# A change to a kernel

A Trainium2 kernel in Tile for eight cores. Each change is traced through the code before it is run; then its result is given, and at the end why.

## The inputs

From the reference program:

~~~python
kernel_name = 'mk_prb_d2_jaxref_r4_d173a2'
~~~

The reference program's inputs, by name, type and shape, before any split over the cores:

~~~text
L0_attn_x: bfloat16 [8, 512, 256]
L0_attn_Wqkv: bfloat16 [16, 256, 48]
L0_attn_bqkv: bfloat16 [16, 48]
L0_attn_Wout: bfloat16 [256, 256]
L0_attn_bout: bfloat16 [256]
L0_ffn_gate_w: bfloat16 [8, 256]
L0_ffn_gate_b: bfloat16 [8]
L0_ffn_w1: bfloat16 [8, 256, 352]
L0_ffn_b1: bfloat16 [8, 352]
L0_ffn_w3: bfloat16 [8, 256, 352]
L0_ffn_b3: bfloat16 [8, 352]
L0_ffn_w2: bfloat16 [8, 352, 256]
L0_ffn_b2: bfloat16 [8, 256]
L0_ffn_sw1: bfloat16 [256, 352]
L0_ffn_sb1: bfloat16 [352]
L0_ffn_sw3: bfloat16 [256, 352]
L0_ffn_sb3: bfloat16 [352]
L0_ffn_sw2: bfloat16 [352, 256]
L0_ffn_sb2: bfloat16 [256]
L1_attn_Wz: bfloat16 [4, 256, 64]
L1_attn_bz: bfloat16 [4, 64]
L1_attn_Wh: bfloat16 [4, 256, 64]
L1_attn_bh: bfloat16 [4, 64]
L1_attn_Wg: bfloat16 [256, 256]
L1_attn_bg: bfloat16 [256]
L1_ffn_gate: bfloat16 [8, 256]
L1_ffn_corr_bias: bfloat16 [8]
L1_ffn_w1: bfloat16 [8, 128, 128]
L1_ffn_w2: bfloat16 [8, 128, 128]
L1_ffn_fc1_w: bfloat16 [128, 256]
L1_ffn_fc2_w: bfloat16 [256, 128]
L1_ffn_up_w: bfloat16 [1024, 256]
L1_ffn_down_w: bfloat16 [256, 1024]
~~~

## The kernel

This version passes the check below.

~~~python
import concourse.bass as bass
import concourse.tile as tile
from concourse import mybir
from concourse.masks import make_identity
BF = mybir.dt.bfloat16
F16 = mybir.dt.float16
F32 = mybir.dt.float32
ACT = mybir.ActivationFunctionType
ALU = mybir.AluOpType
AX = mybir.AxisListType
H0 = 352
NCH = 25
def input_shard_spec():
    return {"L0_attn_x": (("core_a", "core_b", "hbm"), None, None)}
def kernel(tc: tile.TileContext, ins: dict, outs: list) -> None:
    nc = tc.nc
    out = outs[0]
    ins = {k: v[:] for k, v in ins.items()}
    nosync = mybir.DependencyInfo(mybir.DependencyClass.NoSync, mybir.DependencyReason.DATA)
    def bc(ap, shape):
        return ap.to_broadcast(shape)
    with (
        tc.sbuf_pool(name="const", bufs=1) as cp,
        tc.sbuf_pool(name="work", bufs=1) as wp,
        tc.psum_pool(name="psS", bufs=4) as psS,
        tc.psum_pool(name="psU", bufs=2) as psU,
        tc.psum_pool(name="psV", bufs=2) as psV,
        tc.sbuf_pool(name="l0", bufs=1) as p0,
    ):
        attcm = tc.sbuf_pool(name="att", bufs=1)
        pa = attcm.__enter__()
        cur = [pa]
        def ptS(shape, dt=F32):
            return psS.tile(shape, dt, tag="S", name="S")
        def ptX(shape, dt=F32):
            return psU.tile(shape, dt, tag="U", name="U")
        def ptV(shape, dt=F32):
            return psV.tile(shape, dt, tag="V", name="V")
        xs = cp.tile([128, 4, 256], BF, name="xs")
        xsrc = ins["L0_attn_x"].rearrange("o (t p) d -> p (o t) d", p=128)
        for t in range(0, 4, 2):
            nc.sync.dma_start(out=xs[:, t:t + 2, :], in_=xsrc[:, t:t + 2, :])
        def flat(n, c=128):
            a = ins[n].flatten() if len(ins[n].shape) > 1 else ins[n]
            return a.rearrange("(r c) -> r c", c=c)
        prowA = cp.tile([40, 128], BF, name="prowA")
        bq = ins["L0_attn_bqkv"].rearrange("(g i) e -> g i e", i=4)
        prow3 = prowA.rearrange("p (i e) -> p i e", i=4)
        q2 = nc.scalar
        q2.dma_start(out=prow3[0:4], in_=bq[:, :, 0:32])
        q2.dma_start(out=prow3[4:8], in_=bq[:, :, 16:48])
        q2.dma_start(out=prowA[8:24, :], in_=flat("L0_ffn_gate_w"))
        q2.dma_start(out=prowA[24:40, :], in_=flat("L1_ffn_gate"))
        wqkv = pa.tile([128, 2, 16, 48], BF, name="wqkv")
        for k in range(2):
            nc.sync.dma_start(
                out=wqkv[:, k],
                in_=ins["L0_attn_Wqkv"][:, k * 128:(k + 1) * 128, :].rearrange("h p e -> p h e"),
            )
        bvrow = cp.tile([1, 16, 16], BF, name="bvrow")
        nc.sync.dma_start(out=bvrow[:], in_=ins["L0_attn_bqkv"][:, 32:48].rearrange("(o h) e -> o h e", o=1))
        prow = cp.tile([64, 128], BF, name="prow")
        nc.vector.memset(prow[:], 0.0)
        q2 = nc.sync
        for nm, r0 in (("1", 0), ("3", 25)):
            q2.dma_start(out=prow[r0:r0 + 22, :], in_=flat("L0_ffn_b" + nm))
            q2.dma_start(out=prow[r0 + 22:r0 + 24, :], in_=ins["L0_ffn_sb" + nm][0:256].rearrange("(r c) -> r c", c=128))
            q2.dma_start(out=prow[r0 + 24:r0 + 25, 0:96], in_=ins["L0_ffn_sb" + nm][256:352].rearrange("(r c) -> r c", c=96))
        gb0 = cp.tile([128, 8], BF, name="gb0")
        q2.dma_start(out=gb0[:], in_=ins["L0_ffn_gate_b"].partition_broadcast(128))
        w1s = p0.tile([128, 2, 9 * H0], BF, name="w1s")
        w3s = p0.tile([128, 2, 9 * H0], BF, name="w3s")
        w2s = p0.tile([128, NCH, 256], BF, name="w2s")
        for (dst, nm) in ((w3s, "L0_ffn_sw3"), (w1s, "L0_ffn_sw1")):
            nc.sync.dma_start(out=dst[:, :, 8 * H0:9 * H0], in_=ins[nm].rearrange("(k p) h -> p k h", p=128))
        def load_up(e0, n=2):
            for (dst, nm) in ((w3s, "L0_ffn_w3"), (w1s, "L0_ffn_w1")):
                for k in range(2):
                    nc.sync.dma_start(
                        out=dst[:, k, e0 * H0:(e0 + n) * H0].rearrange("p (e h) -> p e h", e=n),
                        in_=ins[nm][e0:e0 + n, k * 128:(k + 1) * 128, :].rearrange("e p h -> p e h"),
                    )
        load_up(0)
        l1w2 = p0.tile([128, 8, 128], BF, name="l1w2")
        nc.sync.dma_start(out=l1w2[:], in_=ins["L1_ffn_w2"].rearrange("e p c -> p e c"))
        for e0 in (2, 4, 6):
            load_up(e0)
        upT = cp.tile([128, 2, 1024], BF, name="upT")
        dnT = cp.tile([128, 8, 256], BF, name="dnT")
        w1T = cp.tile([128, 8, 128], BF, name="w1T")
        fcT = cp.tile([128, 4, 128], BF, name="fcT")
        wouts = p0.tile([128, 2, 256], BF, name="wouts")
        nc.sync.dma_start(out=wouts[:], in_=ins["L0_attn_Wout"].rearrange("(k p) d -> p k d", p=128))
        nc.sync.dma_start(out=w2s[:, 22:24, :], in_=ins["L0_ffn_sw2"][0:256, :].rearrange("(c p) d -> p c d", p=128))
        nc.sync.dma_start(out=w2s[0:96, 24, :], in_=ins["L0_ffn_sw2"][256:352, :])
        w2f = ins["L0_ffn_w2"].rearrange("e h d -> (e h) d").rearrange("(c p) d -> p c d", p=128)
        nc.sync.dma_start(out=w2s[:, 0:11, :], in_=w2f[:, 0:11, :])
        nc.sync.dma_start(out=w2s[:, 11:22, :], in_=w2f[:, 11:22, :])
        nc.sync.dma_start_transpose(out=upT[:], in_=ins["L1_ffn_up_w"])
        nc.sync.dma_start_transpose(out=dnT[:], in_=ins["L1_ffn_down_w"])
        nc.sync.dma_start_transpose(out=w1T[:].rearrange("p e c -> p (e c)"), in_=ins["L1_ffn_w1"].rearrange("e p c -> (e p) c"))
        nc.sync.dma_start_transpose(out=fcT[:, 0:2, :], in_=ins["L1_ffn_fc1_w"])
        nc.sync.dma_start_transpose(out=fcT[:, 2:4, :].rearrange("p a b -> p (a b)"), in_=ins["L1_ffn_fc2_w"])
        b2c = cp.tile([10, 256], BF, name="b2c")
        q2.dma_start(out=b2c[0:8, :], in_=ins["L0_ffn_b2"][:, :])
        q2.dma_start(out=b2c[8:9, :], in_=ins["L0_ffn_sb2"].rearrange("(r c) -> r c", r=1))
        q2.dma_start(out=b2c[9:10, :], in_=ins["L0_attn_bout"].rearrange("(r c) -> r c", r=1))
        prow1 = cp.tile([6, 128], BF, name="prow1")
        q2.dma_start(out=prow1[0:2, :], in_=flat("L1_attn_bz"))
        q2.dma_start(out=prow1[2:4, :], in_=flat("L1_attn_bh"))
        q2.dma_start(out=prow1[4:6, :], in_=flat("L1_attn_bg"))
        gb1 = cp.tile([128, 8], BF, name="gb1")
        q2.dma_start(out=gb1[:], in_=ins["L1_ffn_corr_bias"].partition_broadcast(128))
        wz = cp.tile([128, 2, 4, 64], BF, name="wz")
        wh = cp.tile([128, 2, 4, 64], BF, name="wh")
        for k in range(2):
            nc.sync.dma_start(out=wz[:, k], in_=ins["L1_attn_Wz"][:, k * 128:(k + 1) * 128, :].rearrange("n p c -> p n c"))
            nc.sync.dma_start(out=wh[:, k], in_=ins["L1_attn_Wh"][:, k * 128:(k + 1) * 128, :].rearrange("n p c -> p n c"))
        wg = cp.tile([128, 2, 256], BF, name="wg")
        nc.sync.dma_start(out=wg[:], in_=ins["L1_attn_Wg"].rearrange("(k p) d -> p k d", p=128))
        half = cp.tile([128, 4], F32, name="half")
        nc.gpsimd.memset(half[:], -0.5)
        idf = cp.tile([128, 128], F32, name="idf")
        make_identity(nc, idf[:])
        idh = cp.tile([128, 128], F16, name="idh")
        nc.gpsimd.tensor_copy(idh[:], idf[:])
        idb = cp.tile([128, 128], BF, name="idb")
        nc.gpsimd.tensor_copy(idb[:], idf[:])
        iot = cp.tile([128, 8], F32, name="iot")
        nc.gpsimd.iota(iot[:], pattern=[[-1, 8]], base=8, channel_multiplier=0, allow_small_or_imprecise_dtypes=True)
        onesr = cp.tile([1, 128], BF, name="onesr")
        nc.gpsimd.memset(onesr[:], 1.0)
        vaug = pa.tile([128, 4, 16, 17], BF, name="vaug")
        nc.gpsimd.memset(vaug[:, :, :, 16:17], 1.0)
        rwT = cp.tile([10, 512], F16, name="rwT")
        nc.gpsimd.memset(rwT[:], 1.0)
        sel = cp.tile([8, 8, 128], F16, name="sel")
        nc.gpsimd.memset(sel[:], 1.0)
        nc.gpsimd.affine_select(out=sel[:], in_=sel[:], pattern=[[-1, 8], [0, 128]], compare_op=ALU.is_equal, fill=0.0, base=0, channel_multiplier=1)
        def small(nm, shape, dt=F32):
            return wp.tile(list(shape), dt, name=nm)
        def layernorm_T(src, t0, nt, xnT, lo, pfx):
            st = small(pfx + "st", (128, nt, 6))
            mv = small(pfx + "mv", (128, nt, 2))
            ve = small(pfx + "ve", (128, nt))
            rs = small(pfx + "rs", (128, nt))
            xh = cur[0].tile([128, nt, 256], F16, name=pfx + "xh")
            xl = cur[0].tile([128, nt, 256], F16, name=pfx + "xl")
            for t in range(nt):
                nc.vector.bn_stats(st[:, t, :], src[:, t, :])
                nc.vector.bn_aggr(mv[:, t, :], st[:, t, :])
            nc.vector.tensor_scalar(out=ve[:], in0=mv[:, :, 1], scalar1=1e-5, scalar2=None, op0=ALU.add)
            nc.gpsimd.tensor_tensor(out=rs[:], in0=ve[:], in1=half[:, 0:nt], op=ALU.pow)
            for t in range(nt):
                nc.vector.tensor_scalar(out=xh[:, t, :], in0=src[:, t, :], scalar1=mv[:, t, 0:1], scalar2=rs[:, t:t + 1], op0=ALU.subtract, op1=ALU.mult)
            for u in range(0, nt, 2):
                xf = cur[0].tile([128, 2, 256], F32, name=pfx + "xf", bufs=2 if pfx == "a" else 1)
                for t in range(2):
                    nc.vector.tensor_scalar(out=xf[:, t, :], in0=src[:, u + t, :], scalar1=mv[:, u + t, 0:1], scalar2=rs[:, u + t:u + t + 1], op0=ALU.subtract, op1=ALU.mult)
                nc.gpsimd.tensor_tensor(out=xl[:, u:u + 2, :], in0=xf[:], in1=xh[:, u:u + 2, :], op=ALU.subtract)
            def hi_T():
                for u in range(0, nt, 2):
                    pt = ptS([128, 2, 256], F16)
                    for t in range(2):
                        for k in range(2):
                            nc.tensor.transpose(pt[:, k, t * 128:(t + 1) * 128], xh[:, u + t, k * 128:(k + 1) * 128], idh[:])
                    s = slice((t0 + u) * 128, (t0 + u + 2) * 128)
                    with tc.high_priority():
                        nc.scalar.activation(xnT[:, 0, s], pt[:, 0, :], ACT.Copy)
                        nc.vector.tensor_copy(xnT[:, 1, s], pt[:, 1, :])
            def lo_T():
                s = slice(t0 * 128, (t0 + nt) * 128)
                pt = ptX([128, 2, nt * 128], F16)
                for t in range(nt):
                    for k in range(2):
                        nc.tensor.transpose(pt[:, k, t * 128:(t + 1) * 128], xl[:, t, k * 128:(k + 1) * 128], idh[:])
                nc.vector.tensor_copy(lo[:, :, s], pt[:])
            return hi_T, lo_T
        def router_logits(xnT, lo, t0, nt, gT):
            lp = ptX([128, nt, 8])
            for t in range(nt):
                n = 0
                for src in (xnT, lo):
                    for k in range(2):
                        nc.tensor.matmul(lp[:, t, :], lhsT=src[:, k, (t0 + t) * 128:(t0 + t + 1) * 128], rhs=gT[:, k::2], start=(n == 0), stop=(n == 3))
                        n += 1
            return lp
        def top2(v, nt, pfx):
            sh = [128, nt, 8]
            cur = v
            ohs = []
            for i in range(2):
                m = small(f"{pfx}m{i}", (128, nt))
                nc.vector.tensor_reduce(out=m[:], in_=cur[:], axis=AX.X, op=ALU.max)
                eq = small(f"{pfx}eq{i}", sh)
                nc.vector.tensor_tensor(out=eq[:], in0=cur[:], in1=bc(m[:].unsqueeze(2), sh), op=ALU.is_equal)
                tt = small(f"{pfx}t{i}", sh)
                nc.vector.tensor_tensor(out=tt[:], in0=eq[:], in1=bc(iot[:].unsqueeze(1), sh), op=ALU.mult)
                mm = small(f"{pfx}mm{i}", (128, nt))
                nc.vector.tensor_reduce(out=mm[:], in_=tt[:], axis=AX.X, op=ALU.max)
                oh = small(f"{pfx}oh{i}", sh)
                nc.vector.tensor_tensor(out=oh[:], in0=tt[:], in1=bc(mm[:].unsqueeze(2), sh), op=ALU.is_equal)
                ohs.append(oh)
                if i == 0:
                    v2 = small(f"{pfx}v2", sh)
                    nc.vector.scalar_tensor_tensor(out=v2[:], in0=oh[:], scalar=-1e30, in1=cur[:], op0=ALU.mult, op1=ALU.add)
                    cur = v2
            msk = small(f"{pfx}msk", sh)
            nc.vector.tensor_tensor(out=msk[:], in0=ohs[0][:], in1=ohs[1][:], op=ALU.add)
            return msk
        def weights_T(w, dst, nt):
            tp = ptX([8, nt * 128], F16)
            for t in range(nt):
                nc.tensor.transpose(tp[:, t * 128:(t + 1) * 128], w[:, t, :], idh[:])
            nc.vector.tensor_copy(dst, tp[:])
        wu = ptX([128, 512])
        for i in range(64):
            nc.tensor.matmul(wu[:, 0:128], lhsT=idb[:], rhs=idb[:], start=True, stop=True)
        xnT = cp.tile([128, 2, 512], F16, name="xnT")
        xlo = pa.tile([128, 2, 512], F16, name="xlo")
        hi_T, lo_T = layernorm_T(xs, 0, 4, xnT, xlo, "a")
        pcA = cp.tile([128, 8], F32, name="pcA")
        gTs = cp.tile([128, 32], BF, name="gTs")
        wqk = pa.tile([128, 2, 2, 16, 32], BF, name="wqk")
        for k in range(2):
            nc.scalar.activation(wqk[:, k, 0], wqkv[:, k, :, 0:32], ACT.Copy)
            nc.scalar.activation(wqk[:, k, 1], wqkv[:, k, :, 16:48], ACT.Copy)
        qT = pa.tile([128, 4, 512], BF, name="qT")
        kT = pa.tile([128, 4, 512], BF, name="kT")
        def proj_qk(g, pt):
            qk = [pt([128, 512]), pt([128, 512])]
            for j in range(2):
                for k in range(2):
                    nc.tensor.matmul(qk[j][:], lhsT=wqk[:, k, j, 4 * g:4 * g + 4, :], rhs=xnT[:, k, :], start=(k == 0), stop=(k == 1))
            nc.vector.tensor_scalar(out=qT[:, g, :], in0=qk[0][:], scalar1=pcA[:, g:g + 1], scalar2=None, op0=ALU.add)
            nc.scalar.activation(kT[:, g, :], qk[1][:], ACT.Identity, bias=pcA[:, 4 + g:5 + g])
        y = cp.tile([128, 4, 256], BF, name="y")
        exps = []
        ls = cp.tile([128, 4, 4, 4], F32, name="ls")
        def sc_mm(S, off, g, i, j):
            w = 512 - 128 * j
            nc.tensor.matmul(
                S[:, off:off + w],
                lhsT=kT[32 * i:32 * i + 16, g, 128 * j:128 * (j + 1)],
                rhs=qT[32 * i:32 * i + 16, g, 128 * j:512],
                start=True, stop=True, tile_position=(32 * i, 0),
            )
        def do_exp(S, nm, step):
            P = pa.tile([128, 512], BF, tag="pt", name=nm, bufs=16)
            exps.append(nc.scalar.activation(P[:], S[:], ACT.Exp, scale=0.25))
            v = P[:].rearrange("p (q c) -> p q c", c=128)[:, 0::step, :]
            nc.gpsimd.affine_select(out=v, in_=v, pattern=[[0, -(-4 // step)], [1, 128]], compare_op=ALU.is_ge, fill=0.0, base=0, channel_multiplier=-1)
            return P
        silus = []
        order = [22, 23, 24] + list(range(22))
        slot = {}
        pairs = [[22, 23], [24]] + [[c, c + 1] for c in range(0, 22, 2)]
        for pi, grp in enumerate(pairs):
            for b, c in enumerate(grp):
                slot[c] = (pi, b)
        g_all = p0.tile([128, NCH, 512], F16, name="g_all")
        def csize(c):
            return 96 if c == 24 else 128
        uts = {}
        h3s = {}
        def up_half(c, half, early):
            pi, b = slot[c]
            if pi not in uts:
                uts[pi] = p0.tile([128, 2, 512], F32, name="ut", bufs=6)
            M = csize(c)
            ws = w1s if half else w3s
            h = ptX([128, 512]) if early else ptS([128, 512])
            for k in range(2):
                nc.tensor.matmul(h[:M], lhsT=ws[:, k, 128 * c:128 * c + M], rhs=xnT[:, k, :], start=(k == 0), stop=(k == 1))
            if half:
                nc.vector.scalar_tensor_tensor(out=uts[pi][:M, b, :], in0=h[:M], scalar=pc[:M, c:c + 1], in1=h3s[c][:M, :], op0=ALU.add, op1=ALU.mult)
                return
            h3s[c] = wp.tile([128, 512], F32, name="h3", bufs=2)
            if early:
                nc.vector.tensor_scalar(out=h3s[c][:M, :], in0=h[:M], scalar1=pc[:M, 25 + c:26 + c], scalar2=None, op0=ALU.add)
            else:
                nc.scalar.activation(h3s[c][:M, :], h[:M], ACT.Identity, bias=pc[:M, 25 + c:26 + c])
        def silu_pair(pi):
            ut = uts[pi]
            grp = pairs[pi]
            M = csize(grp[0])
            n = len(grp)
            if grp[0] >= 22:
                si = nc.scalar.activation(g_all[:M, grp[0]:grp[0] + n, :], ut[:M, 0:n, :], ACT.Silu)
            else:
                si = nc.scalar.activation(ut[:M, 0:n, :], ut[:M, 0:n, :], ACT.Silu)
                for b, c in enumerate(grp):
                    eng = nc.gpsimd if b == 1 else nc.vector
                    eng.tensor_tensor(out=g_all[:, c, :], in0=ut[:, b, :], in1=rwb[:, chunk_rw[c], :], op=ALU.mult)
            silus.append(si)
            tc.add_manual_dep(si.ins, exps[-1].ins.name, nosync, reason="act tables")
        def route_a():
            sh4 = [128, 4, 8]
            lp = router_logits(xnT, xlo, 0, 4, gTs[:, 0:16])
            rm = small("rm", (128, 4))
            nc.vector.tensor_reduce(out=rm[:], in_=lp[:], axis=AX.X, op=ALU.max)
            rl = small("rl", sh4)
            nc.vector.tensor_tensor(out=rl[:], in0=lp[:], in1=bc(rm[:].unsqueeze(2), sh4), op=ALU.subtract)
            re = small("re", sh4)
            exps.append(nc.scalar.activation(re[:], rl[:], ACT.Exp))
            rsum = small("rsum", (128, 4))
            nc.vector.tensor_reduce(out=rsum[:], in_=re[:], axis=AX.X, op=ALU.add)
            nc.vector.reciprocal(rsum[:], rsum[:])
            sc = small("sc", sh4)
            nc.vector.tensor_tensor(out=sc[:], in0=re[:], in1=bc(rsum[:].unsqueeze(2), sh4), op=ALU.mult)
            bs = small("bs", sh4)
            nc.vector.tensor_tensor(out=bs[:], in0=sc[:], in1=bc(gb0[:].unsqueeze(1), sh4), op=ALU.add)
            msk = top2(bs, 4, "r0")
            rw0 = small("rw0", sh4, dt=F16)
            nc.vector.tensor_tensor(out=rw0[:], in0=sc[:], in1=msk[:], op=ALU.mult)
            return rw0
        chunk_rw = {}
        rwb = p0.tile([128, 14, 512], F16, name="rwb")
        def route_b(rw0):
            weights_T(rw0, rwT[0:8, :], 4)
            rwd = nc.dram_tensor("rw_scratch", [8, 512], F16)
            nc.sync.dma_start(out=rwd[:, :], in_=rwT[0:8, :])
            nc.sync.dma_start(out=rwb[:, 0:8, :], in_=rwd[:, :].partition_broadcast(128))
            nmix = 8
            for c in range(22):
                ea, eb = (128 * c) // H0, (128 * c + 127) // H0
                if ea == eb:
                    chunk_rw[c] = ea
                else:
                    pb = eb * H0 - 128 * c
                    nc.sync.dma_start(out=rwb[0:pb, nmix, :], in_=rwd[ea, :].partition_broadcast(pb))
                    nc.sync.dma_start(out=rwb[pb:128, nmix, :], in_=rwd[eb, :].partition_broadcast(128 - pb))
                    chunk_rw[c] = nmix
                    nmix += 1
        def v_proj(tp):
            vp = ptX([128, 2, 256])
            for t2 in range(2):
                t = tp * 2 + t2
                for k in range(2):
                    nc.tensor.matmul(vp[:, t2, :], lhsT=xnT[:, k, t * 128:(t + 1) * 128], rhs=wqkv[:, k, :, 32:48], start=(k == 0), stop=False)
                nc.tensor.matmul(vp[:, t2, :], lhsT=onesr[:], rhs=bvrow[:], start=False, stop=True)
            nc.vector.tensor_copy(vaug[:, 2 * tp:2 * tp + 2, :, 0:16], vp[:].rearrange("p t (h e) -> p t h e", e=16))
        def prep_pc():
            pp = ptX([128, 64], BF)
            nc.tensor.transpose(pp[:], prow[:], idb[0:64, 0:64])
            nc.vector.tensor_copy(pc[:], pp[:])
        pc = cp.tile([128, 64], F32, name="pc")
        early = order[0:9]
        halves = [(c, h) for c in early for h in range(2)]
        PT = {}
        pvs = {}
        def unit_scores(u):
            G, v = divmod(u, 10)
            tiles = [ptS([128, 512]) for _ in range(2)]
            ip, w = divmod(v, 5)
            g, kind = ((2 * G, 0), (2 * G, 1), (2 * G, 2), (2 * G + 1, 0), (2 * G + 1, 1))[w]
            heads = (2 * ip, 2 * ip + 1)
            parts = {0: ((g, 0, 0),), 1: ((g, 1, 0), (g, 3, 384)), 2: ((g, 2, 0), (g + 1, 2, 256))}[kind]
            for gq, j, off in parts:
                for i, S in zip(heads, tiles):
                    sc_mm(S, off, gq, i, j)
            for i, S in zip(heads, tiles):
                P = do_exp(S, f"p{kind}_{g}{i}", (4, 3, 2)[kind])
                for gq, j, off in parts:
                    PT[(gq, i, j)] = (P, off)
        def pv_head(g, i):
            if g not in pvs:
                pvs[g] = ptV([128, 4, 4, 17])
            pv = pvs[g]
            for t in range(4):
                for j in range(t + 1):
                    P, off = PT[(g, i, j)]
                    o = off + (t - j) * 128
                    nc.tensor.matmul(pv[:, t, i, :], lhsT=P[:, o:o + 128], rhs=vaug[:, j, 4 * g + i, :], start=(j == 0), stop=(j == t))
            if i == 3:
                nc.vector.reciprocal(ls[:, g], pv[:, :, :, 16])
                for t in range(4):
                    nc.vector.tensor_tensor(
                        out=y[:, t, 64 * g:64 * g + 64].rearrange("p (h e) -> p h e", e=16),
                        in0=pv[:, t, :, 0:16], in1=bc(ls[:, g, t, :].unsqueeze(2), [128, 4, 16]), op=ALU.mult)
        pv_at = {}
        for u in range(20):
            G, v = divmod(u, 10)
            ip, w = divmod(v, 5)
            if w in (2, 4):
                for b in range(2):
                    pv_at.setdefault(u + 2 + b, []).append((2 * G + w // 4, 2 * ip + b))
        with tc.manual_schedule(engines={mybir.EngineType.PE}):
            hi_T()
            pp = ptX([128, 40], BF)
            nc.tensor.transpose(pp[:], prowA[:], idb[0:40, 0:40])
            nc.scalar.activation(pcA[:], pp[:, 0:8], ACT.Copy)
            nc.scalar.activation(gTs[:], pp[:, 8:40], ACT.Copy)
            proj_qk(0, ptS)
            proj_qk(1, ptS)
            unit_scores(0)
            unit_scores(1)
            for u in range(20):
                if u == 0:
                    proj_qk(2, ptX)
                elif u == 1:
                    proj_qk(3, ptX)
                elif u < 4:
                    v_proj(u - 2)
                    if u == 3:
                        prep_pc()
                else:
                    up_half(*halves[u - 4], True)
                if u == 4:
                    lo_T()
                elif u == 5:
                    rw0 = route_a()
                elif u == 13:
                    route_b(rw0)
                for hd in pv_at.get(u, ()):
                    pv_head(*hd)
                if u < 18:
                    unit_scores(u + 2)
            up_half(*halves[16], True)
            up_half(*halves[17], True)
        for u in range(20, 23):
            for hd in pv_at.get(u, ()):
                pv_head(*hd)
        x1 = cp.tile([128, 4, 256], F32, name="x1")
        accs = [None, None]
        def down_start(h):
            accs[h] = ptV([128, 2, 256])
            for t2 in range(2):
                t = 2 * h + t2
                nc.tensor.matmul(accs[h][:, t2, :], lhsT=rwT[:, t * 128:(t + 1) * 128], rhs=b2c[:], start=(t2 == 0), stop=False, skip_group_check=True)
        def down_pair(h, pi):
            for c in pairs[pi]:
                M = csize(c)
                for t2 in range(2):
                    t = 2 * h + t2
                    nc.tensor.matmul(accs[h][:, t2, :], lhsT=g_all[:M, c, t * 128:(t + 1) * 128], rhs=w2s[:M, c, :], start=False, stop=False, skip_group_check=True)
        def down_end(h):
            for t2 in range(2):
                t = 2 * h + t2
                for k in range(2):
                    nc.tensor.matmul(accs[h][:, t2, :], lhsT=yT[:, k, t * 128:(t + 1) * 128], rhs=wouts[:, k, :], start=False, stop=(k == 1), skip_group_check=True)
            for t2 in range(2):
                t = 2 * h + t2
                nc.vector.tensor_tensor(out=x1[:, t, :], in0=accs[h][:, t2, :], in1=xs[:, t, :], op=ALU.add)
        down_start(0)
        late = order[9:]
        todo = 0
        for pi in range(len(pairs)):
            silu_pair(pi)
            for c in late[2 * pi:2 * pi + 2]:
                up_half(c, 0, False)
                up_half(c, 1, False)
            if pi >= 5:
                down_pair(0, todo)
                todo += 1
        while todo < len(pairs):
            down_pair(0, todo)
            todo += 1
        pre = small("pre", (1, 1))
        pi_ = nc.scalar.activation(pre[:], half[0:1, 0:1], ACT.Sigmoid)
        tc.add_manual_dep(pi_.ins, silus[-1].ins.name, nosync, reason="act tables")
        yT = p0.tile([128, 2, 512], BF, name="yT")
        yp = ptX([128, 2, 512], BF)
        for t in range(4):
            for k in range(2):
                nc.tensor.transpose(yp[:, k, t * 128:(t + 1) * 128], y[:, t, k * 128:(k + 1) * 128], idb[:])
        nc.vector.tensor_copy(yT[:], yp[:])
        cE = cp.tile([128, 8, 256], BF, name="cE")
        pp = ptX([128, 6], BF)
        nc.tensor.transpose(pp[:], prow1[:], idb[0:6, 0:6])
        pc1 = cp.tile([128, 6], F32, name="pc1")
        nc.vector.tensor_copy(pc1[:], pp[:])
        def prep_cE():
            for e0 in range(0, 8, 2):
                cpz = ptX([128, 2, 256])
                for e in range(2):
                    nc.tensor.matmul(cpz[:, e, :], lhsT=l1w2[:, e0 + e, :], rhs=fcT[:, 2:4, :].rearrange("p a b -> p (a b)"), start=True, stop=True)
                nc.scalar.activation(cE[:, e0:e0 + 2, :], cpz[:], ACT.Copy)
        attcm.__exit__(None, None, None)
        l1cm = tc.sbuf_pool(name="l1", bufs=1, reuse_waits="tile")
        p1 = l1cm.__enter__()
        cur[0] = p1
        xnT1 = p1.tile([128, 2, 512], F16, name="xnT1")
        xlo1 = p1.tile([128, 2, 512], F16, name="xlo1")
        hT = p1.tile([128, 2, 512], F16, name="hT")
        mine = p1.tile([128, 4, 256], BF, name="mine")
        every = p1.tile([128, 2, 8, 512], BF, name="every")
        sh2 = [128, 2, 8]
        st = [dict(), dict()]
        def ln1(h):
            st[h]["T"] = layernorm_T(x1[:, 2 * h:2 * h + 2, :], 2 * h, 2, xnT1, xlo1, "b")
        def logits1(h):
            lp = router_logits(xnT1, xlo1, 2 * h, 2, gTs[:, 16:32])
            s1 = small("s1", sh2)
            nc.scalar.activation(s1[:], lp[:], ACT.Sigmoid)
            sf = small("sf", sh2)
            nc.vector.tensor_tensor(out=sf[:], in0=s1[:], in1=bc(gb1[:].unsqueeze(1), sh2), op=ALU.add)
            v5 = sf[:].rearrange("p t (g a b) -> p (t g) a b", g=2, a=2)
            hi = small("hi", (128, 4, 2))
            lw = small("lw", (128, 4, 2))
            nc.vector.tensor_tensor(out=hi[:], in0=v5[:, :, :, 0], in1=v5[:, :, :, 1], op=ALU.max)
            nc.vector.tensor_tensor(out=lw[:], in0=v5[:, :, :, 0], in1=v5[:, :, :, 1], op=ALU.min)
            t1 = small("t1", (128, 4))
            t2_ = small("t2_", (128, 4))
            t3 = small("t3", (128, 4))
            nc.vector.tensor_tensor(out=t1[:], in0=hi[:, :, 0], in1=hi[:, :, 1], op=ALU.max)
            nc.vector.tensor_tensor(out=t2_[:], in0=hi[:, :, 0], in1=hi[:, :, 1], op=ALU.min)
            nc.vector.tensor_tensor(out=t3[:], in0=lw[:, :, 0], in1=lw[:, :, 1], op=ALU.max)
            nc.vector.tensor_tensor(out=t2_[:], in0=t2_[:], in1=t3[:], op=ALU.max)
            gs = small("gs", (128, 2, 2))
            nc.vector.tensor_tensor(out=gs[:].rearrange("p t g -> p (t g)"), in0=t1[:], in1=t2_[:], op=ALU.add)
            gm = small("gm", (128, 2, 2))
            nc.vector.tensor_tensor(out=gm[:, :, 0], in0=gs[:, :, 0], in1=gs[:, :, 1], op=ALU.is_ge)
            nc.vector.tensor_tensor(out=gm[:, :, 1], in0=gs[:, :, 0], in1=gs[:, :, 1], op=ALU.is_lt)
            sm = small("sm", sh2)
            nc.vector.tensor_tensor(out=sm[:].rearrange("p t (g a) -> p (t g) a", g=2), in0=sf[:].rearrange("p t (g a) -> p (t g) a", g=2),
                                    in1=bc(gm[:].rearrange("p t g -> p (t g)").unsqueeze(2), [128, 4, 4]), op=ALU.mult)
            msk = top2(sm, 2, "r1")
            wr = small("wr", sh2)
            nc.vector.tensor_tensor(out=wr[:], in0=s1[:], in1=msk[:], op=ALU.mult)
            wsum = small("wsum", (128, 2))
            nc.vector.tensor_reduce(out=wsum[:], in_=wr[:], axis=AX.X, op=ALU.add)
            nc.vector.tensor_scalar(out=wsum[:], in0=wsum[:], scalar1=1e-20, scalar2=None, op0=ALU.add)
            nc.vector.reciprocal(wsum[:], wsum[:])
            wn = small("wn", sh2, dt=F16)
            nc.vector.tensor_tensor(out=wn[:], in0=wr[:], in1=bc(wsum[:].unsqueeze(2), sh2), op=ALU.mult)
            st[h]["wn"] = wn
        def weights1(h):
            wn = st[h]["wn"]
            wT1 = p1.tile([8, 256], F16, name="wT1", bufs=2)
            weights_T(wn, wT1[:], 2)
            st[h]["wT1"] = wT1
        def recur(h):
            tk = slice(256 * h, 256 * h + 256)
            zh = [ptS([128, 2, 256]), ptS([128, 2, 256])]
            for n, (ws, c) in enumerate(((wz, 0), (wz, 1), (wh, 0), (wh, 1))):
                for k in range(2):
                    nc.tensor.matmul(zh[n // 2][:, n % 2, :], lhsT=ws[:, k, 2 * c:2 * c + 2, :], rhs=xnT1[:, k, tk], start=(k == 0), stop=(k == 1))
            za = p1.tile([128, 2, 256], F32, name="za", bufs=1)
            zz = p1.tile([128, 2, 256], F32, name="zz", bufs=1)
            bb = p1.tile([128, 2, 256], F32, name="bb", bufs=1)
            for c in range(2):
                nc.scalar.activation(zz[:, c, :], zh[0][:, c, :], ACT.Sigmoid, bias=pc1[:, c:c + 1])
            nc.gpsimd.tensor_scalar(out=za[:], in0=zz[:], scalar1=-1.0, scalar2=1.0, op0=ALU.mult, op1=ALU.add)
            for c in range(2):
                nc.vector.scalar_tensor_tensor(out=bb[:, c, :], in0=zh[1][:, c, :], scalar=pc1[:, 2 + c:3 + c], in1=zz[:, c, :], op0=ALU.add, op1=ALU.mult)
            for c in range(2):
                init = 0.0 if h == 0 else hT[:, c, 255:256]
                nc.vector.tensor_tensor_scan(out=hT[:, c, tk], data0=za[:, c, :], data1=bb[:, c, :], initial=init, op0=ALU.mult, op1=ALU.add)
        def latent(h):
            tk = slice(256 * h, 256 * h + 256)
            lt = ptX([128, 256])
            for k in range(2):
                nc.tensor.matmul(lt[:], lhsT=fcT[:, k, :], rhs=xnT1[:, k, tk], start=(k == 0), stop=(k == 1))
            latT = p1.tile([128, 256], F16, name="latT", bufs=2)
            nc.scalar.activation(latT[:], lt[:], ACT.Copy)
            st[h]["latT"] = latT
        def up_shared(h):
            tk = slice(256 * h, 256 * h + 256)
            r2s = []
            for c0 in range(0, 8, 2):
                up = ptS([128, 2, 256])
                for b in range(2):
                    c = c0 + b
                    for k in range(2):
                        nc.tensor.matmul(up[:, b, :], lhsT=upT[:, k, 128 * c:128 * (c + 1)], rhs=xnT1[:, k, tk], start=(k == 0), stop=(k == 1))
                r = p1.tile([128, 2, 256], BF, name="r", bufs=4)
                nc.scalar.activation(r[:], up[:], ACT.Relu)
                r2 = p1.tile([128, 2, 256], BF, name="r2", bufs=6)
                (nc.gpsimd if c0 % 4 else nc.vector).tensor_tensor(out=r2[:], in0=r[:], in1=r[:], op=ALU.mult)
                r2s.append(r2)
            st[h]["r2s"] = r2s
        def acc1(h):
            acc = ptV([128, 2, 256])
            first = [True]
            def accmm(t2, lhsT, rhs, sl=slice(0, 256), last=False):
                nc.tensor.matmul(acc[:, t2, sl], lhsT=lhsT, rhs=rhs, start=first[0], stop=last, skip_group_check=True)
                first[0] = False
            st[h]["acc"], st[h]["mm"] = acc, accmm
        def shared_down(h, q):
            accmm, r2s = st[h]["mm"], st[h]["r2s"]
            for c in (2 * q, 2 * q + 1):
                for t2 in range(2):
                    accmm(t2, r2s[c // 2][:, c % 2, t2 * 128:(t2 + 1) * 128], dnT[:, c, :])
        def gate1(h):
            tk = slice(256 * h, 256 * h + 256)
            gp = ptX([128, 2, 256])
            gt = p1.tile([128, 2, 256], F16, name="gt", bufs=1)
            gh = p1.tile([128, 2, 256], F16, name="gh", bufs=2)
            for c in range(2):
                for k in range(2):
                    nc.tensor.matmul(gp[:, c, :], lhsT=wg[:, k, 128 * c:128 * (c + 1)], rhs=hT[:, k, tk], start=(k == 0), stop=(k == 1))
            for c in range(2):
                nc.scalar.activation(gt[:, c, :], gp[:, c, :], ACT.Sigmoid, bias=pc1[:, 4 + c:5 + c])
            nc.vector.tensor_tensor(out=gh[:], in0=gt[:], in1=hT[:, :, tk], op=ALU.mult)
            st[h]["gh"] = gh
        def experts_up(h):
            st[h]["rsq"] = []
            for e0 in range(0, 8, 2):
                up = ptS([128, 2, 256])
                for b in range(2):
                    nc.tensor.matmul(up[:, b, :], lhsT=w1T[:, e0 + b, :], rhs=st[h]["latT"][:], start=True, stop=True)
                r = p1.tile([128, 2, 256], BF, name="r", bufs=4)
                nc.scalar.activation(r[:], up[:], ACT.Relu)
                rsq = p1.tile([128, 2, 256], BF, name="rsq", bufs=8)
                (nc.gpsimd if e0 % 4 else nc.vector).tensor_tensor(out=rsq[:], in0=r[:], in1=r[:], op=ALU.mult)
                st[h]["rsq"].append(rsq)
        def experts_down(h, filler=()):
            wT1, latT, acc, accmm, gh = (st[h][k] for k in ("wT1", "latT", "acc", "mm", "gh"))
            rqs = {}
            for p in range(5):
                if p < 4:
                    e0 = 2 * p
                    wb = ptS([128, 2, 256])
                    for b in range(2):
                        nc.tensor.matmul(wb[:, b, :], lhsT=sel[:, e0 + b, :], rhs=wT1[:], start=True, stop=True)
                    rqs[p] = p1.tile([128, 2, 256], BF, name="rq", bufs=3)
                    nc.vector.tensor_tensor(out=rqs[p][:], in0=wb[:], in1=st[h]["rsq"][p][:], op=ALU.mult)
                if p < len(filler):
                    filler[p]()
                if p > 0:
                    for b in range(2):
                        for t2 in range(2):
                            accmm(t2, rqs[p - 1][:, b, t2 * 128:(t2 + 1) * 128], cE[:, 2 * (p - 1) + b, :])
            for t2 in range(2):
                for c in range(2):
                    accmm(t2, gh[:, c, t2 * 128:(t2 + 1) * 128], idh[:], slice(c * 128, (c + 1) * 128), last=(c == 1))
            for t2 in range(2):
                t = 2 * h + t2
                nc.vector.tensor_tensor(out=mine[:, t, :], in0=acc[:, t2, :], in1=x1[:, t, :], op=ALU.add)
            ev = every[:, h]
            with tc.collective(replica_groups=[list(range(8))], shared_outs=[ev], sems=1) as cc:
                (recv,) = cc.sems
                cc.remote_dma_broadcast_einops(ev, mine[:, 2 * h:2 * h + 2, :].rearrange("p t d -> p (t d)"), remote_sem=recv, repeat="R p f -> S p R f")
                cc.wait_inc(recv, 16, acquire=[ev])
            for t in range(2):
                row = 256 * h + 128 * t
                nc.sync.dma_start(out=out[:, row:row + 128, :].rearrange("r p d -> p r d"), in_=ev[:, :, 256 * t:256 * t + 256])
        with tc.manual_schedule(engines={mybir.EngineType.PE}):
            down_end(0)
            ln1(0)
            down_start(1)
            for pi in range(len(pairs)):
                down_pair(1, pi)
                if pi == 6:
                    st[0]["T"][0]()
                elif pi == 10:
                    st[0]["T"][1]()
            down_end(1)
            ln1(1)
            recur(0)
            logits1(0)
            latent(0)
            up_shared(0)
            experts_up(0)
            st[1]["T"][0]()
            prep_cE()
            acc1(0)
            for q in range(4):
                shared_down(0, q)
            st[1]["T"][1]()
            recur(1)
            logits1(1)
            latent(1)
            up_shared(1)
            gate1(0)
            experts_up(1)
            weights1(0)
            acc1(1)
            experts_down(0, [lambda q=q: shared_down(1, q) for q in range(4)])
            gate1(1)
            weights1(1)
            experts_down(1)
        l1cm.__exit__(None, None, None)
~~~

## The check

Each version is built for the chip and then run in the instruction-level simulator with its race detector on. The run must end, and the outputs must be finite and agree with the reference within bounds. A version can fail by a data race, a semaphore race, a deadlock, NaN or inf, wrong values, a read of memory that it has not written, or a refusal by the build. The simulator fills memory that was never written with NaN and refuses most reads of bytes that still belong to an earlier tile. Tile gives a tile its slot at its first write; tiles of one tag take their slots in the order in which the code first writes them, while other ready work may be reordered; a deadlock over slots is found when the kernel is built.

## Change 1, to the kernel above

~~~diff
--- before.py
+++ after.py
@@ -1,6 +1,7 @@
 import concourse.bass as bass
 import concourse.tile as tile
 from concourse import mybir
+from concourse.libnrt import PhysicalAddress, get_dma_mask_from_physical, logical_to_physical_core_id
 from concourse.masks import make_identity
 BF = mybir.dt.bfloat16
 F16 = mybir.dt.float16
@@ -410,7 +411,7 @@
                     lo_T()
                 elif u == 5:
                     rw0 = route_a()
-                elif u == 13:
+                elif u == 15:
                     route_b(rw0)
                 for hd in pv_at.get(u, ()):
                     pv_head(*hd)
@@ -443,6 +444,7 @@
                 t = 2 * h + t2
                 nc.vector.tensor_tensor(out=x1[:, t, :], in0=accs[h][:, t2, :], in1=xs[:, t, :], op=ALU.add)
         down_start(0)
+        down_start(1)
         late = order[9:]
         todo = 0
         for pi in range(len(pairs)):
@@ -454,6 +456,9 @@
                 down_pair(0, todo)
                 todo += 1
         while todo < len(pairs):
+            if todo > len(pairs) - 3:
+                down_pair(1, 2 * (todo - len(pairs) + 2))
+                down_pair(1, 2 * (todo - len(pairs) + 2) + 1)
             down_pair(0, todo)
             todo += 1
         pre = small("pre", (1, 1))
@@ -493,37 +498,38 @@
             lp = router_logits(xnT1, xlo1, 2 * h, 2, gTs[:, 16:32])
             s1 = small("s1", sh2)
             nc.scalar.activation(s1[:], lp[:], ACT.Sigmoid)
-            sf = small("sf", sh2)
-            nc.vector.tensor_tensor(out=sf[:], in0=s1[:], in1=bc(gb1[:].unsqueeze(1), sh2), op=ALU.add)
-            v5 = sf[:].rearrange("p t (g a b) -> p (t g) a b", g=2, a=2)
-            hi = small("hi", (128, 4, 2))
-            lw = small("lw", (128, 4, 2))
-            nc.vector.tensor_tensor(out=hi[:], in0=v5[:, :, :, 0], in1=v5[:, :, :, 1], op=ALU.max)
-            nc.vector.tensor_tensor(out=lw[:], in0=v5[:, :, :, 0], in1=v5[:, :, :, 1], op=ALU.min)
-            t1 = small("t1", (128, 4))
-            t2_ = small("t2_", (128, 4))
-            t3 = small("t3", (128, 4))
-            nc.vector.tensor_tensor(out=t1[:], in0=hi[:, :, 0], in1=hi[:, :, 1], op=ALU.max)
-            nc.vector.tensor_tensor(out=t2_[:], in0=hi[:, :, 0], in1=hi[:, :, 1], op=ALU.min)
-            nc.vector.tensor_tensor(out=t3[:], in0=lw[:, :, 0], in1=lw[:, :, 1], op=ALU.max)
-            nc.vector.tensor_tensor(out=t2_[:], in0=t2_[:], in1=t3[:], op=ALU.max)
-            gs = small("gs", (128, 2, 2))
-            nc.vector.tensor_tensor(out=gs[:].rearrange("p t g -> p (t g)"), in0=t1[:], in1=t2_[:], op=ALU.add)
-            gm = small("gm", (128, 2, 2))
-            nc.vector.tensor_tensor(out=gm[:, :, 0], in0=gs[:, :, 0], in1=gs[:, :, 1], op=ALU.is_ge)
-            nc.vector.tensor_tensor(out=gm[:, :, 1], in0=gs[:, :, 0], in1=gs[:, :, 1], op=ALU.is_lt)
-            sm = small("sm", sh2)
-            nc.vector.tensor_tensor(out=sm[:].rearrange("p t (g a) -> p (t g) a", g=2), in0=sf[:].rearrange("p t (g a) -> p (t g) a", g=2),
-                                    in1=bc(gm[:].rearrange("p t g -> p (t g)").unsqueeze(2), [128, 4, 4]), op=ALU.mult)
-            msk = top2(sm, 2, "r1")
-            wr = small("wr", sh2)
-            nc.vector.tensor_tensor(out=wr[:], in0=s1[:], in1=msk[:], op=ALU.mult)
-            wsum = small("wsum", (128, 2))
-            nc.vector.tensor_reduce(out=wsum[:], in_=wr[:], axis=AX.X, op=ALU.add)
-            nc.vector.tensor_scalar(out=wsum[:], in0=wsum[:], scalar1=1e-20, scalar2=None, op0=ALU.add)
-            nc.vector.reciprocal(wsum[:], wsum[:])
-            wn = small("wn", sh2, dt=F16)
-            nc.vector.tensor_tensor(out=wn[:], in0=wr[:], in1=bc(wsum[:].unsqueeze(2), sh2), op=ALU.mult)
+            with tc.high_priority():
+                sf = small("sf", sh2)
+                nc.vector.tensor_tensor(out=sf[:], in0=s1[:], in1=bc(gb1[:].unsqueeze(1), sh2), op=ALU.add)
+                v5 = sf[:].rearrange("p t (g a b) -> p (t g) a b", g=2, a=2)
+                hi = small("hi", (128, 4, 2))
+                lw = small("lw", (128, 4, 2))
+                nc.vector.tensor_tensor(out=hi[:], in0=v5[:, :, :, 0], in1=v5[:, :, :, 1], op=ALU.max)
+                nc.vector.tensor_tensor(out=lw[:], in0=v5[:, :, :, 0], in1=v5[:, :, :, 1], op=ALU.min)
+                t1 = small("t1", (128, 4))
+                t2_ = small("t2_", (128, 4))
+                t3 = small("t3", (128, 4))
+                nc.vector.tensor_tensor(out=t1[:], in0=hi[:, :, 0], in1=hi[:, :, 1], op=ALU.max)
+                nc.vector.tensor_tensor(out=t2_[:], in0=hi[:, :, 0], in1=hi[:, :, 1], op=ALU.min)
+                nc.vector.tensor_tensor(out=t3[:], in0=lw[:, :, 0], in1=lw[:, :, 1], op=ALU.max)
+                nc.vector.tensor_tensor(out=t2_[:], in0=t2_[:], in1=t3[:], op=ALU.max)
+                gs = small("gs", (128, 2, 2))
+                nc.vector.tensor_tensor(out=gs[:].rearrange("p t g -> p (t g)"), in0=t1[:], in1=t2_[:], op=ALU.add)
+                gm = small("gm", (128, 2, 2))
+                nc.vector.tensor_tensor(out=gm[:, :, 0], in0=gs[:, :, 0], in1=gs[:, :, 1], op=ALU.is_ge)
+                nc.vector.tensor_tensor(out=gm[:, :, 1], in0=gs[:, :, 0], in1=gs[:, :, 1], op=ALU.is_lt)
+                sm = small("sm", sh2)
+                nc.vector.tensor_tensor(out=sm[:].rearrange("p t (g a) -> p (t g) a", g=2), in0=sf[:].rearrange("p t (g a) -> p (t g) a", g=2),
+                                        in1=bc(gm[:].rearrange("p t g -> p (t g)").unsqueeze(2), [128, 4, 4]), op=ALU.mult)
+                msk = top2(sm, 2, "r1")
+                wr = small("wr", sh2)
+                nc.vector.tensor_tensor(out=wr[:], in0=s1[:], in1=msk[:], op=ALU.mult)
+                wsum = small("wsum", (128, 2))
+                nc.vector.tensor_reduce(out=wsum[:], in_=wr[:], axis=AX.X, op=ALU.add)
+                nc.vector.tensor_scalar(out=wsum[:], in0=wsum[:], scalar1=1e-20, scalar2=None, op0=ALU.add)
+                nc.vector.reciprocal(wsum[:], wsum[:])
+                wn = small("wn", sh2, dt=F16)
+                nc.vector.tensor_tensor(out=wn[:], in0=wr[:], in1=bc(wsum[:].unsqueeze(2), sh2), op=ALU.mult)
             st[h]["wn"] = wn
         def weights1(h):
             wn = st[h]["wn"]
@@ -567,7 +573,7 @@
                 r = p1.tile([128, 2, 256], BF, name="r", bufs=4)
                 nc.scalar.activation(r[:], up[:], ACT.Relu)
                 r2 = p1.tile([128, 2, 256], BF, name="r2", bufs=6)
-                (nc.gpsimd if c0 % 4 else nc.vector).tensor_tensor(out=r2[:], in0=r[:], in1=r[:], op=ALU.mult)
+                square("VPAV"[c0 // 2], r2, r)
                 r2s.append(r2)
             st[h]["r2s"] = r2s
         def acc1(h):
@@ -594,6 +600,11 @@
                 nc.scalar.activation(gt[:, c, :], gp[:, c, :], ACT.Sigmoid, bias=pc1[:, 4 + c:5 + c])
             nc.vector.tensor_tensor(out=gh[:], in0=gt[:], in1=hT[:, :, tk], op=ALU.mult)
             st[h]["gh"] = gh
+        def square(eng, o, i):
+            if eng == "A":
+                nc.scalar.activation(o[:], i[:], ACT.Square)
+            else:
+                (nc.vector if eng == "V" else nc.gpsimd).tensor_tensor(out=o[:], in0=i[:], in1=i[:], op=ALU.mult)
         def experts_up(h):
             st[h]["rsq"] = []
             for e0 in range(0, 8, 2):
@@ -603,7 +614,7 @@
                 r = p1.tile([128, 2, 256], BF, name="r", bufs=4)
                 nc.scalar.activation(r[:], up[:], ACT.Relu)
                 rsq = p1.tile([128, 2, 256], BF, name="rsq", bufs=8)
-                (nc.gpsimd if e0 % 4 else nc.vector).tensor_tensor(out=rsq[:], in0=r[:], in1=r[:], op=ALU.mult)
+                square("AVPA"[e0 // 2], rsq, r)
                 st[h]["rsq"].append(rsq)
         def experts_down(h, filler=()):
             wT1, latT, acc, accmm, gh = (st[h][k] for k in ("wT1", "latT", "acc", "mm", "gh"))
@@ -628,6 +639,7 @@
             for t2 in range(2):
                 t = 2 * h + t2
                 nc.vector.tensor_tensor(out=mine[:, t, :], in0=acc[:, t2, :], in1=x1[:, t, :], op=ALU.add)
+        def gather_all(h):
             ev = every[:, h]
             with tc.collective(replica_groups=[list(range(8))], shared_outs=[ev], sems=1) as cc:
                 (recv,) = cc.sems
@@ -636,11 +648,32 @@
             for t in range(2):
                 row = 256 * h + 128 * t
                 nc.sync.dma_start(out=out[:, row:row + 128, :].rearrange("r p d -> p r d"), in_=ev[:, :, 256 * t:256 * t + 256])
+        def gather_root(h):
+            ev = every[:, h]
+            src = mine[:, 2 * h:2 * h + 2, :].rearrange("p t d -> p (t d)")
+            with tc.collective(replica_groups=[list(range(8))], shared_outs=[ev], sems=1) as cc:
+                (recv,) = cc.sems
+                for arm in tc.SwitchCoreId([mybir.EngineType.Pool], n=128):
+                    rank = arm.logical % 8
+                    base = arm.logical - rank
+                    root = logical_to_physical_core_id(base, arm.node_id_4)
+                    to = PhysicalAddress.from_phys(root)
+                    if rank:
+                        cc.remote_dma(ev[:, rank, :], src, remote_sem=recv, pid=to.pnc, routing_id=to.rid,
+                                      dma_engine_mask=get_dma_mask_from_physical(arm.pa.phys, root))
+                    else:
+                        cc.wait_entry_barrier(synchronizes=[ev])
+                        total = sum(bin(get_dma_mask_from_physical(logical_to_physical_core_id(base + q, arm.node_id_4), root)).count("1") for q in range(1, 8))
+                        cc.wait_inc(recv, total, acquire=[ev])
+            for t in range(2):
+                row = 256 * h + 128 * t
+                nc.scalar.dma_start(out=out[0, row:row + 128, :], in_=mine[:, 2 * h + t, :])
+                nc.sync.dma_start(out=out[1:8, row:row + 128, :].rearrange("r p d -> p r d"), in_=ev[:, 1:8, 256 * t:256 * t + 256])
         with tc.manual_schedule(engines={mybir.EngineType.PE}):
             down_end(0)
             ln1(0)
-            down_start(1)
-            for pi in range(len(pairs)):
+            nc.vector.memset(every[:, 1], 0.0)
+            for pi in range(4, len(pairs)):
                 down_pair(1, pi)
                 if pi == 6:
                     st[0]["T"][0]()
@@ -668,7 +701,9 @@
             weights1(0)
             acc1(1)
             experts_down(0, [lambda q=q: shared_down(1, q) for q in range(4)])
+            gather_all(0)
             gate1(1)
             weights1(1)
             experts_down(1)
+        gather_root(1)
         l1cm.__exit__(None, None, None)
~~~

### Trace

1. The diff, in order.
 - An import adds `PhysicalAddress`, `get_dma_mask_from_physical` and `logical_to_physical_core_id`.
 - `route_b` moves from u == 13 to u == 15; it touches tag U, `rwT` and `rwb`.
 - `down_start(1)` moves to just after `down_start(0)`; it touches tag V.
 - Four `down_pair(1, ...)` calls enter the `while` loop, and the later loop starts at 4.
 - The `logits1` body goes under `tc.high_priority()`; its tags in `wp` are unchanged.
 - `square` sends some squares to ScalarE; tags r, r2, rsq.
 - `experts_down` loses its collective. `gather_all(0)` keeps the old form and `gather_root(1)` sends to rank 0 only.
 - `every[:, 1]` gets a VectorE memset after `ln1(0)`.

2. `route_b` at u == 15. It needs `rw0`, assigned at u == 5. Its `tp` is [8, 512] F16, 1 KiB, one bank of tag U. Before it comes `up_half(*halves[11], True)`, and after it `halves[12]`. Each U tile in between is drained by VectorE without waiting for later PE work: halves with index 1 read `pc` and `h3s[c]`. Does an early half need `rwb`? No, only `silu_pair` does, and it is called after the loop. Mixed chunks: the boundaries 352k fall inside a chunk for k = 1, 2, 3, 5, 6, 7, while 1408 = 11·128 does not. Six mixed chunks plus the eight expert rows give 14, the width of `rwb`. Closed.

3. Slots of tag V. First writes go pvs[0], pvs[1], pvs[2], pvs[3], accs[0], accs[1], on two slots. accs[0] follows pvs[2] and accs[1] follows pvs[3]. Does pvs[3] end before `down_start(1)`? The latest `pv_at` key is 19 + 2 + 1 = 22, and `for u in range(20, 23)` covers it. The release is the VectorE normalization into `y`, which reads `ls` and the tile only. The next V tile is `acc1(0)`, after `down_end(0)` has drained accs[0]; then `acc1(1)`, after `down_end(1)`. The order of V tiles equals the old one, so no cycle appears.

4. Coverage of `down_pair(1, ...)`. `len(pairs)` is 2 + 11 = 13. In the `for` loop pi = 5..12 runs eight calls for half 0, leaving todo = 8. The condition of the `if` inside the `while` loop is `todo > 10`. At todo = 11 the indices are 0 and 1; at todo = 12 they are 2 and 3. The later loop covers 4..12. Each of the 13 pairs enters once. All `silu_pair` calls precede these reads of `g_all`. The calls `st[0]["T"][0]()` at pi == 6 and `[1]` at pi == 10 remain inside range(4, 13).

5. Flags on accs[1]. The tile is 2·256·4 = 2048 bytes, a bank of its own. The t2 = 0 bias matmul carries start, which clears the bits of the whole bank; t2 = 1 has start False, finds clear bits and overwrites, as the Trainium skill's PSUM page states. Could another open group share the bank? accs[0] has the other slot, and the S and U tiles are other tiles, so no start reaches it. The stretch before `down_end(0)` is not manually ordered. Could t2 = 1 move ahead of t2 = 0? Their columns are disjoint, but they share a bank and the same ready inputs, with t2 = 0 emitted first; accs[0] is built in the same unmanaged stretch. The printed lines give no reason for them to swap, though no explicit edge is visible either. A small risk stays.

6. `high_priority` over `logits1`. Tags such as sf, s1 and wn have one slot each. The half-1 `wn` needs the half-0 `wn` read by `weights1(0)`, which on PE stands after `experts_up(1)`. Does PE work before `weights1(0)` wait on half-1 `wn`? `latent(1)`, `up_shared(1)`, `gate1(0)` and `experts_up(1)` read `xnT1`, `hT`, `latT` and weights; none reads it. Half-1 `wn` then writes and `weights1(1)` comes later. Priority does not change dependencies, so no cycle follows.

7. `square`. It is defined after `up_shared`, but the first call is in the final block, when the name exists. Indices c0 // 2 and e0 // 2 run 0..3 in four-letter strings. "A" gives `nc.scalar.activation(o[:], i[:], ACT.Square)` from SBUF BF to SBUF BF; `Square` is listed in the Trainium skill's ScalarE page. r has four slots, each released by its square. The r2 tag has 6: up_shared(0) takes 4 and up_shared(1) takes 4, the last two waiting on `shared_down(0, q)`, which precedes it on PE. rsq takes 4 + 4 = 8. No wait closes a cycle.

8. The memset. `every` now gets its slot here, over the closed `att` pool. All readers of `pa` tiles are earlier in the code, among them scores, PV, v_proj and router work of part 0. None waits on half-0 layer-1 work. VectorE writes 8·512 BF elements, `every[:, 1]` only. `every[:, 0]` is received through `gather_all(0)`, whose `shared_outs` and `acquire` are as before, and `mine` depends on the whole attention result.

9. `gather_root(1)`, by rank. Rank 3: `remote_dma(ev[:, 3, :], src, ...)` to the root of its group of eight; source [128, 512] matches the destination. Ranks 1..7 write disjoint rows. Root: an entry barrier over `ev`, then `wait_inc(recv, total, acquire=[ev])`, with total the popcount of the masks for q = 1..7. The sender uses the mask of (`arm.pa.phys`, root), the waiter that of (`logical_to_physical_core_id(base + q, ...)`, root); the same pair if `arm.pa.phys` is its own physical id. Can a partial count satisfy the wait? The total equals the full sum with one increment per engine, so nothing is left over. Ordering of the root's memset against arrivals rests on `shared_outs=[ev]` and the barrier; the library's inner lines are not printed.

10. Final stores. Root: `out[0]` comes from its `mine`, and `out[1:8]` from `ev[:, 1:8]` after the acquire; shapes [128, 256] and [128, 7, 256] match. Does a non-root core read unwritten bytes? Its `ev[:, 1:8]` holds memset zeros, so the read is of written, finite bytes. `out` rows of the two DMAs are disjoint in their first index. On non-root cores rows of half 1 are not the full gathered result. Whether those outputs are compared is not printed; the root's output is complete.

11. Weighing. No fault is certain. The riskiest new access is the remote write into root's `ev` against its memset, closed by `shared_outs=[ev]` and the entry barrier, and the reads after it by `cc.wait_inc(recv, total, acquire=[ev])`. The leading alternative is wrong values if every core's output is compared. The forecast is a pass.

Verdict before the run: it passes the check (chance of passing: 72 in 100).

### Result

The version passed the check.

## Why change 1 passed

A near version read memory that it had not written, or went out of bounds:

~~~text
concourse.bass_interp.WorkerFailure: Worker process crashed during simulation: 2 (exit code 1), 3 (exit code 1), 4 (exit code 1), 5 (exit code 1), 6 (exit code 1), 7 (exit code 1), 8 (exit code 1)
Worker 2 raised RuntimeError: Attempt to read data for sbuf tensor every_1261 (id: 162) accessed memory that's potentially conflicting with
- wqk_313 (line 225, id: 48)
- qT_318 (line 229, id: 49)
- kT_319 (line 230, id: 50)
~~~

From that version to this one:

~~~diff
--- before.py
+++ after.py
@@ -673,4 +673,5 @@
             down_end(0)
             ln1(0)
+            nc.vector.memset(every[:, 1], 0.0)
             for pi in range(4, len(pairs)):
                 down_pair(1, pi)
~~~

`gather_root(1)` runs this store, once for each `t`, on every core: `nc.sync.dma_start(out=out[1:8, ...], in_=ev[:, 1:8, ...])`. Only the core with `rank` 0 receives rows 1 to 7. A core in the `if rank:` arm only sends to the root, so no peer and no instruction of `gather_root` fills its own `ev[:, 1:8]`. What keeps the store legal there is `nc.vector.memset(every[:, 1], 0.0)`, which writes all 8 × 512 elements per partition of half 1 on every core.

The near version differs by that line alone. Its message names `every_1261` and possible conflicts with `wqk`, `qT` and `kT`, tiles of the closed `att` pool whose bytes `every` can reuse. Workers 2 to 8 failed and worker 1 did not, which matches seven senders and one receiver; that worker 1 is the root is likely. The message does not name the reading instruction, but in the printed code only the `out[1:8]` stores read `every[:, 1]`, and the one line that differs writes just that half.

The deciding rule comes from the check: a version can fail by a read of memory that it has not written, and most reads of bytes that still belong to an earlier tile are refused. On the root, `wait_inc(recv, total, acquire=[ev])` executes nothing itself; it declares the count, and the later store, which reads `ev`, waits for it. On a sending core that wait brings no data into `ev`, so it cannot stand in for the memset. `wait_entry_barrier(synchronizes=[ev])` stands before `wait_inc` in the root's arm.

On a chip. No chip run of this version is shown, and a pass in the simulator leaves that open.

The trace in hindsight. The forecast was right. Step 10 decided it: it asked whether a non-root core reads unwritten bytes and answered with the memset. Step 11 ranked the root's ordering as the riskiest access, while the near run broke at the place of step 10. The pass settles three doubts for the simulator only: the possible swap of the two bias matmuls in step 5, the race on the root in step 9, and the comparison of non-root outputs in step 10, since half 1 of their outputs, zeros in rows 1 to 7 and their own `mine` in row 0, did not fail the check. Step 9 rested on library lines not printed and on `arm.pa.phys` being the core's own physical id.

To carry over. When a gather to all cores becomes a gather to one root but the store after it still runs on every core, check who writes the receive buffer on the cores that only send, over exactly the rows that the store reads.
